# Filler matmuls on the tensor engine around the attention loop, routing tail and expert start

A Trainium2 kernel in raw Bass, reviewed for correctness before it was run.

## The reference

~~~python
import numpy as np
import jax
import jax.numpy as jnp
def _softmax(x, axis=-1):
    return jax.nn.softmax(x, axis=axis)
def _gelu(x):
    return jax.nn.gelu(x, approximate=True)
def _silu(x):
    return jax.nn.silu(x)
def _sigmoid(x):
    return jax.nn.sigmoid(x)
def _layernorm(x, axis=-1, eps=1e-05):
    m = jnp.mean(x, axis=axis, keepdims=True)
    v = jnp.var(x, axis=axis, keepdims=True)
    return (x - m) / jnp.sqrt(v + eps)
def _scatter_add(tgt, idx, src, axis=0):
    return tgt.at[idx].add(src)
def _segment_sum(src, seg, n):
    return jax.ops.segment_sum(src, seg, n)
kernel_name = 'mk_seq_preln_d2_jaxref_r8_aaabb5'
def setup_inputs(seed: int=0):
    np.random.seed(seed)
    _w = jnp.asarray
    def _L0_attn_setup():
        import jax, jax.numpy as jnp
        import numpy as np
        D_MODEL = 256
        D_INNER = 256
        D_XB = 128
        D_STATE = 128
        NHEADS = D_INNER // D_STATE
        NKV = D_XB // D_STATE
        NREP = NHEADS // NKV
        D_CONV = 4
        CHUNK = 128
        INTER = 1024
        EPS = 1e-05
        BATCH, SEQ = (2, 256)
        def _rmsnorm(x, w, eps=EPS):
            v = jnp.mean(x * x, axis=-1, keepdims=True)
            return x * jax.lax.rsqrt(v + eps) * w
        def _segsum(x):
            T = x.shape[-1]
            cs = jnp.cumsum(x, axis=-1)
            seg = cs[..., :, None] - cs[..., None, :]
            mask = jnp.tril(jnp.ones((T, T), bool))
            return jnp.where(mask, seg, -jnp.inf)
        def _ssd(X, dA, Bm, Cm, chunk):
            b, l, h, p = X.shape
            c = l // chunk
            X = X.reshape(b, c, chunk, h, p)
            Bm = Bm.reshape(b, c, chunk, h, -1)
            Cm = Cm.reshape(b, c, chunk, h, -1)
            dA = dA.reshape(b, c, chunk, h).transpose(0, 3, 1, 2)
            dA_cs = jnp.cumsum(dA, axis=-1)
            L = jnp.exp(_segsum(dA))
            Y_diag = jnp.einsum('bclhn,bcshn,bhcls,bcshp->bclhp', Cm, Bm, L, X)
            decay_states = jnp.exp(dA_cs[..., -1:] - dA_cs)
            states = jnp.einsum('bcshn,bhcs,bcshp->bchpn', Bm, decay_states, X)
            states = jnp.concatenate([jnp.zeros_like(states[:, :1]), states], axis=1)
            chunk_decay = jnp.exp(_segsum(jnp.pad(dA_cs[..., -1], ((0, 0), (0, 0), (1, 0)))))
            new_states = jnp.einsum('bhzc,bchpn->bzhpn', chunk_decay, states)
            prev_states = new_states[:, :-1]
            Y_off = jnp.einsum('bclhn,bchpn,bhcl->bclhp', Cm, prev_states, jnp.exp(dA_cs))
            return (Y_diag + Y_off).reshape(b, l, h, p)
        key = jax.random.key(seed)
        ks = jax.random.split(key, 8)
        conv_dim = 2 * D_XB + D_INNER
        proj_dim = 2 * D_INNER + 2 * D_XB + NHEADS
        g = lambda k, shape, sc: jax.random.normal(k, shape, jnp.float32) * sc
        return {'hidden_states': jax.random.normal(ks[0], (BATCH, SEQ, D_MODEL), jnp.float32), 'ln1_w': jnp.ones((D_MODEL,), jnp.float32), 'W_in': g(ks[1], (D_MODEL, proj_dim), 0.02), 'conv_w': g(ks[2], (D_CONV, conv_dim), 0.2), 'conv_b': jnp.zeros((conv_dim,), jnp.float32), 'dt_bias': jnp.log(jnp.expm1(jnp.linspace(0.001, 0.1, NHEADS))).astype(jnp.float32), 'A_log': jnp.log(jnp.linspace(1.0, 16.0, NHEADS)).astype(jnp.float32), 'D': jnp.ones((NHEADS,), jnp.float32), 'norm_w': jnp.ones((D_INNER,), jnp.float32), 'W_out': g(ks[3], (D_INNER, D_MODEL), 0.02), 'ln2_w': jnp.ones((D_MODEL,), jnp.float32), 'w1': g(ks[4], (D_MODEL, INTER), 0.02), 'w3': g(ks[5], (D_MODEL, INTER), 0.02), 'w2': g(ks[6], (INTER, D_MODEL), 0.02)}
    _L0_attn_in = _L0_attn_setup()
    def _L0_ffn_setup():
        import math
        import jax, jax.numpy as jnp
        import numpy as np
        DIM = 256
        RANK = 8
        B, T = (4, 512)
        def _orthogonal(key, n):
            a = jax.random.normal(key, (n, n), dtype=jnp.float32)
            q, r = jnp.linalg.qr(a)
            q = q * jnp.sign(jnp.diagonal(r))[None, :]
            return q
        key = jax.random.key(seed)
        kx, kf = jax.random.split(key)
        x = jax.random.normal(kx, (B, T, DIM), dtype=jnp.float32)
        fkeys = jax.random.split(kf, RANK)
        factors = jnp.stack([_orthogonal(fkeys[r], DIM) * (r + 1) ** (-0.5) for r in range(RANK)])
        bias = jnp.zeros((DIM,), dtype=jnp.float32)
        return {'x': x, 'factors': factors, 'bias': bias}
    _L0_ffn_in = _L0_ffn_setup()
    def _L1_attn_setup():
        import jax, jax.numpy as jnp
        import numpy as np
        IGNORE = -100000.0
        key = jax.random.key(seed)
        ks = jax.random.split(key, 5)
        b, s, d_model = (4, 256, 256)
        n_q, n_kv, d_head = (32, 8, 64)
        std = 0.02
        return {'normalized_resid_pre': jax.random.normal(ks[0], (b, s, d_model), jnp.float32), 'W_Q': jax.random.normal(ks[1], (n_q, d_model, d_head), jnp.float32) * std, 'W_K': jax.random.normal(ks[2], (n_kv, d_model, d_head), jnp.float32) * std, 'W_V': jax.random.normal(ks[3], (n_kv, d_model, d_head), jnp.float32) * std, 'W_O': jax.random.normal(ks[4], (n_kv, d_head, d_model), jnp.float32) * std}
    _L1_attn_in = _L1_attn_setup()
    def _L1_ffn_setup():
        import jax, jax.numpy as jnp
        import numpy as np
        E, TOP_K, H, I = (8, 2, 256, 704)
        key = jax.random.key(seed)
        k1, k2, k3, k4, k5 = jax.random.split(key, 5)
        s = 0.02
        return {'hidden_states': jax.random.normal(k1, (2, 128, H), dtype=jnp.float32), 'gate_w': jax.random.normal(k2, (E, H), dtype=jnp.float32) * s, 'w1': jax.random.normal(k3, (E, I, H), dtype=jnp.float32) * s, 'w3': jax.random.normal(k4, (E, I, H), dtype=jnp.float32) * s, 'w2': jax.random.normal(k5, (E, H, I), dtype=jnp.float32) * s}
    _L1_ffn_in = _L1_ffn_setup()
    _d = {'L0_attn_hidden_states': _L0_attn_in['hidden_states'], 'L0_attn_ln1_w': _L0_attn_in['ln1_w'], 'L0_attn_W_in': _L0_attn_in['W_in'], 'L0_attn_conv_w': _L0_attn_in['conv_w'], 'L0_attn_conv_b': _L0_attn_in['conv_b'], 'L0_attn_dt_bias': _L0_attn_in['dt_bias'], 'L0_attn_A_log': _L0_attn_in['A_log'], 'L0_attn_D': _L0_attn_in['D'], 'L0_attn_norm_w': _L0_attn_in['norm_w'], 'L0_attn_W_out': _L0_attn_in['W_out'], 'L0_attn_ln2_w': _L0_attn_in['ln2_w'], 'L0_attn_w1': _L0_attn_in['w1'], 'L0_attn_w3': _L0_attn_in['w3'], 'L0_attn_w2': _L0_attn_in['w2'], 'L0_ffn_factors': _L0_ffn_in['factors'], 'L0_ffn_bias': _L0_ffn_in['bias'], 'L1_attn_W_Q': _L1_attn_in['W_Q'], 'L1_attn_W_K': _L1_attn_in['W_K'], 'L1_attn_W_V': _L1_attn_in['W_V'], 'L1_attn_W_O': _L1_attn_in['W_O'], 'L1_ffn_gate_w': _L1_ffn_in['gate_w'], 'L1_ffn_w1': _L1_ffn_in['w1'], 'L1_ffn_w3': _L1_ffn_in['w3'], 'L1_ffn_w2': _L1_ffn_in['w2']}
    _x0 = _d['L0_attn_hidden_states']
    _d['L0_attn_hidden_states'] = jax.random.normal(jax.random.fold_in(jax.random.key(seed), 1), (1, 1024, 256), dtype=_x0.dtype)
    del _x0
    return _d
def reference(L0_attn_hidden_states, L0_attn_ln1_w, L0_attn_W_in, L0_attn_conv_w, L0_attn_conv_b, L0_attn_dt_bias, L0_attn_A_log, L0_attn_D, L0_attn_norm_w, L0_attn_W_out, L0_attn_ln2_w, L0_attn_w1, L0_attn_w3, L0_attn_w2, L0_ffn_factors, L0_ffn_bias, L1_attn_W_Q, L1_attn_W_K, L1_attn_W_V, L1_attn_W_O, L1_ffn_gate_w, L1_ffn_w1, L1_ffn_w3, L1_ffn_w2):
    def _L0_attn_ref(hidden_states, ln1_w, W_in, conv_w, conv_b, dt_bias, A_log, D, norm_w, W_out, ln2_w, w1, w3, w2):
        import jax, jax.numpy as jnp
        import numpy as np
        D_MODEL = 256
        D_INNER = 256
        D_XB = 128
        D_STATE = 128
        NHEADS = D_INNER // D_STATE
        NKV = D_XB // D_STATE
        NREP = NHEADS // NKV
        D_CONV = 4
        CHUNK = 128
        INTER = 1024
        EPS = 1e-05
        BATCH, SEQ = (2, 256)
        def _rmsnorm(x, w, eps=EPS):
            v = jnp.mean(x * x, axis=-1, keepdims=True)
            return x * jax.lax.rsqrt(v + eps) * w
        def _segsum(x):
            T = x.shape[-1]
            cs = jnp.cumsum(x, axis=-1)
            seg = cs[..., :, None] - cs[..., None, :]
            mask = jnp.tril(jnp.ones((T, T), bool))
            return jnp.where(mask, seg, -jnp.inf)
        def _ssd(X, dA, Bm, Cm, chunk):
            b, l, h, p = X.shape
            c = l // chunk
            X = X.reshape(b, c, chunk, h, p)
            Bm = Bm.reshape(b, c, chunk, h, -1)
            Cm = Cm.reshape(b, c, chunk, h, -1)
            dA = dA.reshape(b, c, chunk, h).transpose(0, 3, 1, 2)
            dA_cs = jnp.cumsum(dA, axis=-1)
            L = jnp.exp(_segsum(dA))
            Y_diag = jnp.einsum('bclhn,bcshn,bhcls,bcshp->bclhp', Cm, Bm, L, X)
            decay_states = jnp.exp(dA_cs[..., -1:] - dA_cs)
            states = jnp.einsum('bcshn,bhcs,bcshp->bchpn', Bm, decay_states, X)
            states = jnp.concatenate([jnp.zeros_like(states[:, :1]), states], axis=1)
            chunk_decay = jnp.exp(_segsum(jnp.pad(dA_cs[..., -1], ((0, 0), (0, 0), (1, 0)))))
            new_states = jnp.einsum('bhzc,bchpn->bzhpn', chunk_decay, states)
            prev_states = new_states[:, :-1]
            Y_off = jnp.einsum('bclhn,bchpn,bhcl->bclhp', Cm, prev_states, jnp.exp(dA_cs))
            return (Y_diag + Y_off).reshape(b, l, h, p)
        b, l, _ = hidden_states.shape
        res = hidden_states
        h = _rmsnorm(hidden_states, ln1_w)
        zxbcdt = h @ W_in
        splits = np.cumsum([D_INNER, D_XB, D_XB, D_INNER]).tolist()
        z, xv, Bv, Cv, dt = jnp.split(zxbcdt, splits, axis=-1)
        xBC = jnp.concatenate([xv, Bv, Cv], axis=-1)
        xp = jnp.pad(xBC, ((0, 0), (D_CONV - 1, 0), (0, 0)))
        conv = sum((xp[:, k:k + l, :] * conv_w[k] for k in range(D_CONV))) + conv_b
        xBC = jax.nn.silu(conv)
        xv, Bv, Cv = jnp.split(xBC, [D_XB, 2 * D_XB], axis=-1)
        xh = jnp.repeat(xv.reshape(b, l, NKV, D_STATE), NREP, axis=2)
        Bh = jnp.repeat(Bv.reshape(b, l, NKV, D_STATE), NREP, axis=2)
        Ch = Cv.reshape(b, l, NHEADS, D_STATE)
        dt = jax.nn.softplus(dt + dt_bias)
        a = -jnp.exp(A_log)
        dA = dt * a
        X = xh * dt[..., None]
        y = _ssd(X, dA, Bh, Ch, CHUNK)
        y = y + D[None, None, :, None] * xh
        y = y.reshape(b, l, D_INNER)
        y = _rmsnorm(y * jax.nn.silu(z), norm_w)
        h = y @ W_out
        h = res + h
        res2 = h
        h = _rmsnorm(h, ln2_w)
        h = jax.nn.silu(h @ w1) * (h @ w3) @ w2
        return res2 + h
    def _L0_ffn_ref(x, factors, bias):
        import math
        import jax, jax.numpy as jnp
        import numpy as np
        DIM = 256
        RANK = 8
        B, T = (4, 512)
        def _orthogonal(key, n):
            a = jax.random.normal(key, (n, n), dtype=jnp.float32)
            q, r = jnp.linalg.qr(a)
            q = q * jnp.sign(jnp.diagonal(r))[None, :]
            return q
        rank = factors.shape[0]
        mixed = jnp.einsum('btd,rde->bte', x, factors)
        mixed = mixed / math.sqrt(rank) + bias
        return mixed
    def _L1_attn_ref(normalized_resid_pre, W_Q, W_K, W_V, W_O):
        import jax, jax.numpy as jnp
        import numpy as np
        IGNORE = -100000.0
        x = normalized_resid_pre
        b, s, _ = x.shape
        n_kv, d_head = (W_K.shape[0], W_K.shape[2])
        n_q = W_Q.shape[0]
        g = n_q // n_kv
        q = jnp.einsum('bpd,hdk->bphk', x, W_Q)
        k = jnp.einsum('bpd,ndk->bpnk', x, W_K)
        v = jnp.einsum('bpd,ndk->bpnk', x, W_V)
        gq = q.reshape(b, s, n_kv, g, d_head).transpose(0, 1, 3, 2, 4)
        scores = jnp.einsum('bqgnh,bknh->bnqk', gq, k) / jnp.sqrt(jnp.float32(d_head))
        causal = jnp.triu(jnp.ones((s, s), dtype=bool), k=1)
        scores = jnp.where(causal, IGNORE, scores)
        pattern = jax.nn.softmax(scores, axis=-1)
        z = jnp.einsum('bknh,bnqk->bqnh', v, pattern)
        attn_out = jnp.einsum('bqnh,nhd->bqd', z, W_O)
        return attn_out
    def _L1_ffn_ref(hidden_states, gate_w, w1, w3, w2):
        import jax, jax.numpy as jnp
        import numpy as np
        E, TOP_K, H, I = (8, 2, 256, 704)
        orig_shape = hidden_states.shape
        x = hidden_states.reshape(-1, H)
        T = x.shape[0]
        router_logits = x @ gate_w.T
        probs = jax.nn.softmax(router_logits, axis=-1)
        topk_vals, topk_idx = jax.lax.top_k(probs, TOP_K)
        topk_vals = topk_vals / jnp.sum(topk_vals, axis=-1, keepdims=True)
        combine = jnp.zeros((T, E), dtype=x.dtype)
        combine = combine.at[jnp.arange(T)[:, None], topk_idx].add(topk_vals)
        g = jnp.einsum('th,eih->tei', x, w1)
        u = jnp.einsum('th,eih->tei', x, w3)
        a = jax.nn.silu(g) * u
        y = jnp.einsum('tei,ehi->teh', a, w2)
        out = jnp.einsum('te,teh->th', combine, y)
        return out.reshape(orig_shape)
    x = L0_attn_hidden_states
    x = x + _L0_attn_ref(_layernorm(x, axis=-1), L0_attn_ln1_w, L0_attn_W_in, L0_attn_conv_w, L0_attn_conv_b, L0_attn_dt_bias, L0_attn_A_log, L0_attn_D, L0_attn_norm_w, L0_attn_W_out, L0_attn_ln2_w, L0_attn_w1, L0_attn_w3, L0_attn_w2)
    x = x + _L0_ffn_ref(_layernorm(x, axis=-1), L0_ffn_factors, L0_ffn_bias)
    x = x + _L1_attn_ref(_layernorm(x, axis=-1), L1_attn_W_Q, L1_attn_W_K, L1_attn_W_V, L1_attn_W_O)
    x = x + _L1_ffn_ref(_layernorm(x, axis=-1), L1_ffn_gate_w, L1_ffn_w1, L1_ffn_w3, L1_ffn_w2)
    return x
_drawn_inputs = setup_inputs
def setup_inputs(seed=0):
    import zlib
    import numpy as np
    out = dict(_drawn_inputs(seed))
    spreads = {'L0_attn_ln1_w': (1.0, 0.2),
     'L0_attn_conv_b': (0.0, 0.1),
     'L0_attn_D': (1.0, 0.6),
     'L0_attn_norm_w': (1.0, 0.2),
     'L0_attn_ln2_w': (1.0, 0.6),
     'L0_ffn_bias': (0.0, 0.1)}
    factors = {'L0_attn_dt_bias': 8.0,
     'L0_attn_A_log': 8.0,
     'L0_attn_w1': 3.056,
     'L0_attn_w3': 3.011,
     'L0_attn_w2': 3.011,
     'L1_attn_W_Q': 8.0,
     'L1_attn_W_K': 8.0,
     'L1_attn_W_V': 8.0,
     'L1_attn_W_O': 8.0,
     'L1_ffn_gate_w': 6.842,
     'L1_ffn_w1': 6.034,
     'L1_ffn_w3': 5.946,
     'L1_ffn_w2': 5.966}
    for name, (base, spread) in spreads.items():
        noise = np.random.default_rng([zlib.crc32(name.encode()), seed]).standard_normal(out[name].shape)
        drawn = base * np.exp(spread * noise) if base else spread * noise
        out[name] = jnp.asarray(drawn.astype(out[name].dtype))
    for name, factor in factors.items():
        out[name] = (out[name] * factor).astype(out[name].dtype)
    return out
~~~

## The kernel before

This version passed the check below.

Parts that the change does not touch are left out, as marked.

~~~python
from contextlib import ExitStack
import numpy as np
import concourse.bass as bass
from concourse import mybir
F32 = mybir.dt.float32
F32R = mybir.dt.float32r
BF16 = mybir.dt.bfloat16
I32 = mybir.dt.int32
U32 = mybir.dt.uint32
ALU = mybir.AluOpType
ACT = mybir.ActivationFunctionType
AX_X = mybir.AxisListType.X
P = 128
T = 1024
TT = T // P
D = 256
KD = D // P
GT = 4
GROUPS = TT // GT
GW = GT * P
EPS = 1e-5
H_SSD = 2
N_IN = 770
CONV_BLOCKS = 4
TAPS = 4
FF = 1024
FB = FF // P
RANK = 8
HEADS = 8
DH = 64
QH = 32 // HEADS
QKV = HEADS * DH
QB = QKV // P
E = 8
I = 704
IH = I // 2
IB = (I + P - 1) // P
ILAST = I - (IB - 1) * P
TOP = 2
TILES_MAX = TOP * T // P + E - 1
SLOT_TILES = E * TT + 1
SLOT_W = D + 4
MASK = -1.0e30
C_LN1, C_NORM, C_LN2, C_CONVW, C_CONVB, C_DTB, C_ALOG, C_D = 0, 2, 4, 6, 22, 26, 28, 30
N_SMALL = 32
C_IDENT, C_LE, C_GT, C_LT, C_ONES, C_NEGS, C_NEGA, C_IOTA = 0, 128, 256, 384, 512, 640, 768, 896
C_TOKEN = C_IOTA + 24
N_CONST = C_TOKEN + TT + 1
def build(nc, x_in, small_in, const_in, w_in, w_out, f_w13, f_w2, factors, ffn_bias, wq, wk, wv, wo,
          gate, m_w1, m_w3, m_w2, m_w2t, out):
    slots_in = nc.dram_tensor("expert_in", [SLOT_TILES * P, SLOT_W], F32, kind="Internal").ap()
    with ExitStack() as ctx:
        def sb(name, cols, dt=F32):
            return ctx.enter_context(nc.sbuf_tensor(name, [P, cols], dt))
        def sem(name):
            return ctx.enter_context(nc.semaphore(name))
# ... lines 57 to 64 left out
        def overlay(name, below, cols):
            with ExitStack() as scope:
                if below:
                    scope.enter_context(nc.sbuf_tensor(name + "_below", [P, below], F32))
                return scope.enter_context(nc.sbuf_tensor(name, [P, cols], F32R))
        K_AT = 2 * E * KD * I - QB * T
        k_hi = view(overlay("k_hi", K_AT, QB * T), 0, QB, T)
        R_AT = K_AT - 2 * QB * P
        FAC_AT = -(-KD * N_IN // 8) * 8
        WQ_AT = FAC_AT + RANK * KD * D
# ... lines 75 to 77 left out
        A_AT = WQ_AT + QH * KD * QKV + 2 * KD * T
# ... lines 79 to 136 left out
        gate_t = sb("gate_sb", KD * E); gate_sb = view(gate_t, 0, KD, E)
        ident_b = sb("ident_b", P, BF16)
        neg_s = sb("neg_s", H_SSD * P, BF16)
        neg_a = sb("neg_a", P, BF16)
        stats_t = sb("stats", TT * 6); stats = view(stats_t, 0, TT, 6)
# ... lines 142 to 177 left out
        with nc.sbuf_tensor("rows", [P, 2 * TT * D + KD * T + TT * SLOT_W], F32) as rows_t:
# ... lines 179 to 192 left out
        ps = ctx.enter_context(nc.psum_tensor("ps", [P, 8, 512], F32))
# ... lines 194 to 250 left out
        FILLS = GROUPS * 12
        W_PARTS = ((0, 0), (1, 0), (0, 1))
        PARTS = ((0, 0), (0, 1), (1, 0))
# ... lines 254 to 264 left out
        PAIRS = HEADS // 2
        STEPS = TT * PAIRS
# ... lines 267 to 270 left out
        WIDE = GT * HEADS
        def pT_banks(u):
            return 4 if u >= WIDE else 4 + u % 2
        def score_banks(u):
            m, h = divmod(u, 2)
            return 2 * h if m // PAIRS >= GT else 2 * (m % 2) + h
        def score_row(u):
            at = score_banks(u)
# ... lines 279 to 282 left out
        PH_MIX, PH_FFN, PH_FAC, PH_ATT, PH_MOE = range(5)
        NORMS = [(PH_MIX, 0), (PH_MIX, 1), (PH_FFN, 0), (PH_FFN, 1), (PH_FAC, 0), (PH_ATT, 0), (PH_FAC, 1), (PH_ATT, 1)]
# ... lines 285 to 291 left out
        IN_FILLS = [(g, fb) for g in range(GROUPS) for fb in range(2, 6)] + [(g, fb) for g in range(GROUPS)
                                                                            for fb in range(2)]
        LAST = TILES_MAX - 1
        @block.sync
        def _(sp):
# ... lines 297 to 330 left out
            for e in range(below_k, E):
                pairs_over = -(-(E * KD * I + (e + 1) * KD * I - K_AT) // T)
                sp.wait_ge(s_sc, (TT - 1) * HEADS + 2 * min(pairs_over, PAIRS))
                sp.dma_start(ew3[:, e], m_w3[:, e]).then_inc(s_e13, 16)
            sp.wait_ge(s_sc, TT * HEADS)
# ... lines 336 to 365 left out
        def _(pool):
# ... lines 367 to 452 left out
            def split_queries(m):
                i, pair = divmod(m, PAIRS)
                if m >= PAIRS:
                    pool.wait_ge(s_sc, 2 * (m - PAIRS) + 2)
                q = qT[:, pair, i * P:(i + 1) * P]
                nc.gpsimd.tensor_copy(q_hi[:, pair, :], q).then_inc(s_qhi, 1)
# ... lines 459 to 501 left out
            pool.wait_ge(s_out, (TT + 1) * 16)
            return_rows(0, 0, first=True)
            return_rows(1, 1)
            with pool.Fori(1, LAST // 2) as j:
# ... lines 506 to 509 left out
        def _(act):
# ... lines 511 to 530 left out
            def projected(q):
                g, fb = IN_FILLS[q]
                act.wait_ge(s_proj, q + 1)
                bank = ps[:, 2 + q % 4, :]
                if fb < 2:
                    last = nc.scalar.activation(zs[:, fb, g * GW:(g + 1) * GW], bank, ACT.Silu)
                else:
                    c = fb - 2
                    nc.scalar.copy(xpad[:, c, TAPS - 1 + g * GW:TAPS - 1 + (g + 1) * GW], bank)
                    last = nc.scalar.activation(
                        cv[:, c, g * GW:(g + 1) * GW], bank, ACT.Identity,
                        scale=small[:, C_CONVW + 4 * c + 3:C_CONVW + 4 * c + 4],
                        bias=small[:, C_CONVB + c:C_CONVB + c + 1])
# ... lines 544 to 661 left out
            for m in range(STEPS + 6):
                i, rel = divmod(m, PAIRS)
                wide = 2 * m > WIDE
                if rel == 1 and i >= 2:
# ... lines 666 to 719 left out
            for b in range(2):
                slot_tile_hi(b, b)
            next_weights(0, first=True)
            def body(i, b, first=False):
                slot_tile_hi(i + 2, b)
                expert_aT(i, b)
                next_weights(i + 1)
                expert_y(i, b, first)
            body(0, 0, first=True)
            body(1, 1, first=True)
            with act.Fori(1, LAST // 2 - 1) as j:
                for b in range(2):
# ... lines 732 to 739 left out
        def _(dve):
# ... lines 741 to 745 left out
            V = nc.vector
# ... lines 747 to 806 left out
            dve.wait_ge(s_const, 16)
            V.tensor_copy(ident_b[:, :], ident)
            for h in range(H_SSD):
                V.tensor_copy(neg_s[:, h * P:(h + 1) * P], cst[:, C_NEGS:C_NEGS + P])
            V.tensor_copy(neg_a[:, :], cst[:, C_NEGA:C_NEGA + P]).then_inc(s_cbf, 1)
            dve.wait_ge(s_small, 16)
# ... lines 813 to 994 left out
            def row_max(u):
                dve.wait_ge(s_sc, u + 1)
                V.tensor_reduce(nmax[:, u:u + 1], score_row(u), AX_X, ALU.max, negate=True).then_inc(s_max, 1)
            def probs_feature_major(u):
                w = (u // HEADS + 1) * P - 512
# ... lines 1000 to 1010 left out
            def attended_normalised(i):
                dve.wait_ge(s_inv, i + 1)
                dve.wait_ge(s_pv, (i + 1) * PAIRS)
                if i >= 1:
                    dve.wait_ge(s_ao, i)
# ... lines 1016 to 1030 left out
            def route_max(t):
                dve.wait_ge(s_lg, t + 1)
                V.tensor_reduce(rs[0][:, t:t + 1], ps[:, 6 + t % 2, D:D + E], AX_X, ALU.max,
                                negate=True).then_inc(s_lmax, 1)
            def route_choice(t):
                dve.wait_ge(s_lexp, t + 1)
# ... lines 1037 to 1063 left out
            for m in range(STEPS + 6):
                i, rel = divmod(m, PAIRS)
                wide = WIDE < 2 * m <= 2 * STEPS
                if wide:
# ... lines 1068 to 1074 left out
                    row_max(2 * m + 1)
                if wide:
                    probs_feature_major(2 * m - 1)
                if rel == 0 and 1 <= i <= TT:
                    reciprocals(i - 1)
                if rel == 2 and 1 <= i <= TT:
                    attended_normalised(i - 1)
                if rel == 3 and 1 <= i <= TT:
                    add_attention(i - 1)
                    route_variance(i - 1)
                if rel == 0 and i >= 2:
                    route_max(i - 2)
                if rel == 1 and i >= 2:
                    route_tail(i - 2)
                    route_slots(i - 2)
            link(V.tensor_scalar(rs[8], iota[:, 0:E], float(P), None, ALU.mult))
            link(V.scalar_tensor_tensor(rs[9], iota[:, 0:E], -float(T), base_e[:, TT, :], ALU.mult, ALU.add))
            link(V.tensor_tensor(prob_e, rs[9].unsqueeze(2).broadcast_to([P, E, TT]),
                                 rs[8].unsqueeze(1).broadcast_to([P, E, TT]), ALU.is_gt))
            link(V.tensor_reduce(rs[9], prob_e, AX_X, ALU.add))
            link(V.tensor_tensor_scan(rs[8], cst[:, C_ONES:C_ONES + E], rs[9], 0.0, ALU.mult, ALU.add))
            link(V.tensor_tensor(ecmp, iota.unsqueeze(2).broadcast_to([P, 24, E]),
                                 rs[8].unsqueeze(1).broadcast_to([P, 24, E]), ALU.is_ge))
            link(V.tensor_reduce(eid_f, ecmp, AX_X, ALU.add))
            link(V.tensor_tensor(ecmp, ecmp, rs[9].unsqueeze(1).broadcast_to([P, 24, E]), ALU.mult))
            first_tile = bias_sb[:, 192:216]
            link(V.tensor_reduce(first_tile, ecmp, AX_X, ALU.add))
            V.tensor_scalar(eid[:, :], eid_f, float(E - 1), None, ALU.min).then_inc(s_eid, 1)
            link(V.scalar_tensor_tensor(first_tile, eid_f, float(TT), first_tile, ALU.mult, ALU.subtract))
            link(V.tensor_tensor(first_tile, first_tile, iota, ALU.add))
            V.tensor_scalar(region[:, :], first_tile, float(SLOT_TILES - 1), None, ALU.min).then_inc(s_table, 1)
            def expert_act(i, b):
                dve.wait_ge(s_esg, i + 1)
                dve.wait_ge(s_eu, i + 1)
                V.tensor_tensor(ea[:, b, 0:I], eg, lin_cols, ALU.mult).then_inc(s_ea, 1)
            def expert_xT(i, b):
                dve.wait_ge(s_xhi, i + 1)
                V.tensor_tensor(xsT[1][b], ps[:, 7, 0:D].rearrange("p (k t) -> p k t", k=KD), xsT[0][b].bitcast(F32),
                                ALU.subtract).then_inc(s_exT, 1)
                now = bass.ds(i, 1)
                V.tensor_copy(dest[:, now], xs[:, b, D:D + 1])
                V.tensor_scalar(w_first[:, now], xs[:, b, D + 1:D + 2], eid_f[:, now], xs[:, b, D + 2:D + 3],
                                ALU.is_equal, ALU.mult)
                V.tensor_scalar(w_second[:, now], xs[:, b, D + 1:D + 2], eid_f[:, now], xs[:, b, D + 3:D + 4],
                                ALU.not_equal, ALU.mult).then_inc(s_dest, 1)
            def weights_lo(i, w, e):
                dve.wait_ge(s_whi[w], i + 1)
                hi, lo = (a[:, :, w * I:(w + 1) * I] for a in split_w)
                V.tensor_tensor(lo, expert_w(e, w), hi.bitcast(F32), ALU.subtract).then_inc(s_wlo[w], 1)
            def expert_of(i):
                return nc.vector.value_load(eid[0:1, bass.ds(i, 1)], min_val=0, max_val=E - 1)
            def slot_tails(i, b, first=False):
                dve.wait_ge(s_dest, i + 1)
                if not first:
                    dve.wait_ge(s_eys, 16 * (i - 1))
                now = bass.ds(i, 1)
                V.tensor_copy(dest_now[:, b:b + 1], dest[:, now])
                V.tensor_tensor(w_now[:, b:b + 1], w_first[:, now], w_second[:, now], ALU.add).then_inc(s_now, 1)
            def expert_aT(i, b):
                dve.wait_ge(s_eat, i + 1)
                V.tensor_copy(eaT[:, b, 4:6, :].rearrange("p a b -> p (a b)"), ps[:, 5, 0:2 * P]).then_inc(s_ead, 1)
            dve.wait_ge(s_pt, TT * HEADS)
            V.memset(ea[:, :, I:], 0.0).then_inc(s_eapad, 1)
            dve.wait_ge(s_eid, 1)
            e = expert_of(0)
            weights_lo(0, 0, e)
            expert_xT(0, 0)
            weights_lo(0, 1, e)
            expert_xT(1, 1)
            expert_act(0, 0)
            e = expert_of(1)
            for w in range(2):
                weights_lo(1, w, e)
            def body(i, b, first=False):
                e = expert_of(i + 2)
                expert_xT(i + 2, b)
                expert_aT(i, b)
                slot_tails(i, b, first)
                expert_act(i + 1, 1 - b)
                for w in range(2):
                    weights_lo(i + 2, w, e)
            body(0, 0, first=True)
            body(1, 1, first=True)
            with dve.Fori(1, LAST // 2 - 1) as j:
                for b in range(2):
                    body(2 * j + b, b)
            body(LAST - 2, 0)
            expert_aT(LAST - 1, 1)
            expert_act(LAST, 0)
            slot_tails(LAST - 1, 1)
            expert_aT(LAST, 0)
            slot_tails(LAST, 0)
        @block.tensor
        def _(pe):
            mm = nc.tensor.matmul
            def transposes(ph, g):
                before = norms_to(ph, g) - 1
                if before:
                    pe.wait_ge(s_hT, before)
                lo_before = sum(p in (PH_FFN, PH_ATT) for p, _ in NORMS[:before])
                if lo_before:
                    pe.wait_ge(s_hTlo, lo_before)
                for t in range(g * GT, (g + 1) * GT):
                    pe.wait_ge(s_hh, GT * before + t % GT + 1)
                    for k in range(KD):
                        last = nc.tensor.transpose(ps[:, k, (t % GT) * P:(t % GT + 1) * P],
                                                   hh[:, t, k * P:(k + 1) * P], ident)
                last.then_inc(s_tr, 1)
            pe.wait_ge(s_ident, 16)
            transposes(PH_MIX, 0)
            pe.wait_ge(s_win, 16)
            for q, (g, fb) in enumerate(IN_FILLS):
                if q < 2 * CONV_BLOCKS and q % CONV_BLOCKS == 0:
                    pe.wait_ge(s_hT, g + 1)
                if q == 2:
                    transposes(PH_MIX, 1)
                if q == CONV_BLOCKS:
                    for t in range(TT):
                        for k in range(KD):
                            last = mm(ps[:, 6, 64 + H_SSD * t:64 + H_SSD * (t + 1)], hT[:, k, t * P:(t + 1) * P],
                                      win_sb[:, k, 6 * P:], start=(k == 0), stop=(k == KD - 1))
                    last.then_inc(s_dtp, 1)
                if q >= 4:
                    pe.wait_ge(s_evac, q - 3)
                for k in range(KD):
                    last = mm(ps[:, 2 + q % 4, :], win_sb[:, k, fb * P:(fb + 1) * P],
                              hT[:, k, g * GW:(g + 1) * GW], start=(k == 0), stop=(k == KD - 1))
                last.then_inc(s_proj, 1)
            pe.wait_ge(s_const, 16)
            pe.wait_ge(s_dtv, 4)
            da = dts_t[:, 16:32]
            mm(ps[:, 6, 0:16], gt_m, da, start=True, stop=True)
            mm(ps[:, 6, 16:32], ones, da, start=True, stop=True).then_inc(s_decp, 1)
            def front(c):
                cols = slice(c * P, (c + 1) * P)
                if c == 0:
                    pe.wait_ge(s_cbf, 1)
                    pe.wait_ge(s_evac, len(IN_FILLS))
                if c in (0, GT):
                    pe.wait_ge(s_xbc, (c // GT + 1) * CONV_BLOCKS)
                if c >= 1:
                    pe.wait_ge(s_tok, c)
                for k in range(2):
                    last = nc.tensor.transpose(ps[:, 0, k * P:(k + 1) * P], cv[:, k, cols], ident)
                last.then_inc(s_front_tr, 1)
                pe.wait_ge(s_ramp, c + 1)
                if c >= 1:
                    pe.wait_ge(s_exp, c)
                rmp = ramp[:, c % 2]
                mm(ps[:, 2, 0:2 * P], gt_m, rmp, start=True, stop=False)
                mm(ps[:, 2, 0:2 * P], ident_b[:, :], neg_s[:, :], start=False, stop=True)
                mm(ps[:, 2, 2 * P:4 * P], ones, rmp, start=True, stop=True).then_inc(s_front_seg, 1)
                if c >= 1:
                    pe.wait_ge(s_mt, c)
                mm(ps[:, 1, 0:2 * P], cv[:, 1, cols], cv[:, 2:4, cols], start=True, stop=True).then_inc(s_front_g, 1)
            def back(c):
                b = c % 2
                if c >= 1:
                    pe.wait_ge(s_state, c)
                if c < TT - 1:
                    pe.wait_ge(s_ddx, c + 1)
                    mm(ps[:, 5, 0:2 * P], tok[:, b, P:2 * P], ddx[:, b], start=True, stop=True).then_inc(s_st, 1)
                pe.wait_ge(s_mt, c + 1)
                if c >= 2:
                    pe.wait_ge(s_yg, c - 1)
                last = mm(ps[:, 3 + b, 0:2 * P], tok[:, b, 0:P], mt[:, b], start=True, stop=(c == 0))
                if c:
                    pe.wait_ge(s_ce, c)
                    for h in range(H_SSD):
                        last = mm(ps[:, 3 + b, h * P:(h + 1) * P], state[:, b, h], ce[:, b, h * P:(h + 1) * P],
                                  start=False, stop=(h == 1))
                last.then_inc(s_y, 1)
            def square_sum(c):
                pe.wait_ge(s_sq, c + 1)
                for h in range(H_SSD):
                    last = mm(ps[:, 7, c:c + 1], sq[:, c % 2, h * P:(h + 1) * P], ones[:, 0:1],
                              start=(h == 0), stop=(h == 1))
                last.then_inc(s_ss, 1)
            front(0)
            for c in range(TT):
                if c < TT - 1:
                    front(c + 1)
                back(c)
                if c:
                    square_sum(c - 1)
            square_sum(TT - 1)
            pe.wait_ge(s_wn, KD)
            for t in range(TT):
                for k in range(KD):
                    last = mm(mixer_bank(t), yg[:, k, t * P:(t + 1) * P], wout_sb[:, k, :],
                              start=(k == 0), stop=(k == KD - 1))
                last.then_inc(s_mo, 1)
            transposes(PH_FFN, 0)
            def mixing(g):
                pe.wait_ge(s_fsum, 1)
                pe.wait_ge(s_hT, norms_to(PH_FAC, g))
                for t in range(g * GT, (g + 1) * GT):
                    for k in range(KD):
                        last = mm(mixing_bank(t), hT[:, k, t * P:(t + 1) * P], mixed_w[:, k, :],
                                  start=(k == 0), stop=(k == KD - 1))
                    last.then_inc(s_mx, 1)
            pe.wait_ge(s_ffnw, 32)
            pe.wait_ge(s_r2, TT)
            for g in range(GROUPS):
                pe.wait_ge(s_hT, norms_to(PH_FFN, g))
                for f in range(FB):
# ... lines 1281 to 1284 left out
                    for w in range(2):
                        for part, (pw, ph) in enumerate(W_PARTS):
                            if f == 0 and ph:
                                pe.wait_ge(s_hTlo, g + 1)
                            for k in range(KD):
                                last = mm(ps[:, 2 + 2 * w + q % 2, :],
                                          fw13_split[pw][:, w * KD + k, f * P:(f + 1) * P],
                                          hT_split[ph][:, k, g * GW:(g + 1) * GW],
# ... lines 1293 to 1295 left out
                for t in range(g * GT, (g + 1) * GT):
# ... lines 1297 to 1303 left out
                    for part, (pw, pa) in enumerate(W_PARTS):
                        if t % GT == 0 and pa:
                            pe.wait_ge(s_alo, (g + 1) * FB)
                        for f in range(FB):
                            last = mm(ps[:, 6 + t % 2, 0:D], ffn_a[pa][:, f, (t % GT) * P:(t % GT + 1) * P],
                                      fw2_split[pw][:, f, :], start=(part == 0 and f == 0),
                                      stop=(part == 2 and f == FB - 1))
                    last.then_inc(s_fo, 1)
            transposes(PH_ATT, 0)
            pe.wait_ge(s_pwlo, 3)
            for q in range(GROUPS * 12):
                g, j = divmod(q, 12)
                if q == 1:
                    transposes(PH_FAC, 1)
                if q == 3:
                    mixing(1)
                if q == 9:
                    transposes(PH_ATT, 1)
                if j == 0:
                    pe.wait_ge(s_hT, norms_to(PH_ATT, g))
                if q == 0:
                    pe.wait_ge(s_x2, GT)
                if q == 4:
                    pe.wait_ge(s_x1, TT)
                if q >= 6:
                    if is_k(q - 6) or q % 2:
                        pe.wait_ge(s_qd, vector_fills(q - 6))
                    else:
                        pe.wait_ge(s_qa, scalar_fills(q - 6))
                bank = ps[:, 2 + q % 6, :]
                for part, (pw, ph) in enumerate(W_PARTS):
                    if j == 0 and ph:
                        pe.wait_ge(s_hTlo, GROUPS + g + 1)
                    for k in range(KD):
                        ends = dict(start=(part == 0 and k == 0), stop=(part == 2 and k == KD - 1))
                        if j < 8:
                            at = k * QKV + (j % 4) * P
                            last = mm(bank, qkv_w[pw][:, j // 4, at:at + P], hT_split[ph][:, k, g * GW:(g + 1) * GW],
                                      **ends)
                        else:
                            t = g * GT + j - 8
                            last = mm(bank, hT_split[ph][:, k, t * P:(t + 1) * P],
                                      qkv_w[pw][:, 2, k * QKV:(k + 1) * QKV], **ends)
                last.then_inc(s_qkv, 1)
            pe.wait_ge(s_qa, scalar_fills(FILLS - GT - 1))
            pe.wait_ge(s_qd, vector_fills(FILLS - GT - 1))
            def scores(m):
                i, pair = divmod(m, PAIRS)
                if i >= GT:
                    pe.wait_ge(s_pr, 2 * m)
                elif m >= 2:
                    pe.wait_ge(s_pr, 2 * (m - 1))
                pe.wait_ge(s_qs, m + 1)
                banks = [score_banks(2 * m + h) for h in range(2)]
                diag, c = i // GT, (i % GT) * P
                for h in range(2):
                    mm(ps[:, banks[h] + diag, c:c + P], ident_b[:, :], neg_a[:, :], start=True, stop=True, skip_group_check=True)
                for part, (q, k) in enumerate(((q_hi, k_hi), (q_lo, k_hi), (q_hi, k_lo))):
                    for a in range(diag + 1):
                        w = min((i + 1) * P - a * 512, 512)
                        for h in range(2):
                            half = slice(h * DH, (h + 1) * DH)
                            last = mm(ps[:, banks[h] + a, 0:w], q[half, pair, :], k[half, pair, a * 512:a * 512 + w],
                                      start=(part == 0 and a < diag), stop=(part == 2), skip_group_check=True)
                            if part == 2 and a == diag:
                                last.then_inc(s_sc, 1)
            def probs_transposed(u):
                i, n = divmod(u, HEADS)
                pe.wait_ge(s_pr, u + 1)
                if u >= WIDE:
                    pe.wait_ge(s_pT, u)
                    if u > WIDE:
                        pe.wait_ge(s_pTv, u - WIDE)
                elif u >= 2:
                    pe.wait_ge(s_pT, u - 1)
                for j in range(i + 1):
                    last = nc.tensor.transpose(ps[:, pT_banks(u) + j // 4, (j % 4) * P:(j % 4 + 1) * P],
                                               probs[u % 4][:, j * P:(j + 1) * P], ident)
                last.then_inc(s_pt, 1)
            def attended(m):
                i, pair = divmod(m, PAIRS)
                pe.wait_ge(s_pT, 2 * m + 2)
                if 2 * m >= WIDE:
                    pe.wait_ge(s_pTv, 2 * m + 2 - WIDE)
                if pair == 0 and i >= 1:
                    pe.wait_ge(s_inv, i)
                for j in range(i + 1):
                    for h in range(2):
                        n = 2 * pair + h
                        last = mm(ps[h * DH:(h + 1) * DH, 6 + i % 2, pair * P:(pair + 1) * P],
                                  v_sb[:, j, n * DH:(n + 1) * DH], pT[(2 * m + h) % 4][:, j * P:(j + 1) * P],
                                  start=(j == 0), stop=(j == i))
                last.then_inc(s_pv, 1)
            def reciprocals_transposed(i):
                pe.wait_ge(s_pinv, i + 1)
                if i >= 1:
                    pe.wait_ge(s_cnt_read, i)
                for pair in range(PAIRS):
                    last = nc.tensor.transpose(ps[:, 6 + (i + 1) % 2, pair * P:(pair + 1) * P],
                                               inv_cols[:, pair * P:(pair + 1) * P], ident)
                last.then_inc(s_inv_tr, 1)
            def attention_out(i):
                pe.wait_ge(s_zT, i + 1)
                for c in range(QB):
                    last = mm(ps[:, 6 + i % 2, 0:D], zT[:, c, :], wo_sb[:, c, :], start=(c == 0), stop=(c == QB - 1))
                last.then_inc(s_ao, 1)
            pe.wait_ge(s_wo, 16)
            def route_transposed(i):
                pe.wait_ge(s_hh, TT * PH_MOE + i + 1)
                for k in range(KD):
                    last = nc.tensor.transpose(ps[:, 6 + i % 2, k * P:(k + 1) * P], hh[:, i, k * P:(k + 1) * P], ident)
                last.then_inc(s_rT, 1)
            def route_logits(i):
                pe.wait_ge(s_rTc, i + 1)
                for k in range(KD):
                    last = mm(ps[:, 6 + i % 2, D:D + E], routed_T[:, i % 2, k * P:(k + 1) * P], gate_sb[:, k, :],
                              start=(k == 0), stop=(k == KD - 1))
                last.then_inc(s_lg, 1)
            def route_counts(i):
                pe.wait_ge(s_chosen, i + 1)
                mm(ps[:, 6 + i % 2, D + E:D + 2 * E], lt_m, chosen[:, i, :], start=True, stop=True)
                mm(ps[:, 6 + i % 2, D + 2 * E:D + 3 * E], ones, chosen[:, i, :], start=True, stop=True).then_inc(s_cnt, 1)
            pe.wait_ge(s_gate, 32)
            for m in range(STEPS + 6):
                i, rel = divmod(m, PAIRS)
                if m < STEPS:
                    scores(m)
                if m == 1:
                    pe.wait_ge(s_qa, scalar_fills(FILLS - 1))
                    pe.wait_ge(s_qd, vector_fills(FILLS - 1))
                if rel == 2 and 1 <= i <= TT:
                    reciprocals_transposed(i - 1)
                if rel == 3 and 1 <= i <= TT:
                    attention_out(i - 1)
                if rel == 0 and i >= 2:
                    route_transposed(i - 2)
                if 1 <= m <= WIDE // 2:
                    probs_transposed(2 * m - 2)
                if 1 <= m <= STEPS:
                    probs_transposed(2 * m - 1)
                if rel == 1 and i >= 2:
                    route_counts(i - 2)
                if 2 <= m <= STEPS + 1:
                    attended(m - 2)
                if rel == 0 and i >= 2:
                    route_logits(i - 2)
                if WIDE // 2 <= m < STEPS:
                    probs_transposed(2 * m)
            def expert_x(i, b):
                pe.wait_ge(s_xs[b], 8 * (i - b) + 16)
                for k in range(KD):
                    last = nc.tensor.transpose(ps[:, 7, k * P:(k + 1) * P], xs[:, b, k * P:(k + 1) * P], ident)
                last.then_inc(s_ext, 1)
            def expert_up(i, b):
                pe.wait_ge(s_exT, i + 1)
                for a in range(3):
                    if a < 2:
                        pe.wait_ge(s_wlo[a], i + 1)
                    c0, c1 = a * 512, min((a + 1) * 512, 2 * I)
                    for k in range(KD):
                        for px, pw in PARTS:
                            last = mm(up_flat[:, c0:c1], xsT[px][b][:, k, :], split_w[pw][:, k, c0:c1],
                                      start=(k == 0 and px == pw), stop=(k == KD - 1 and px == 1))
                    if a:
                        last.then_inc((s_eg, s_eu)[a - 1], 1)
            def expert_aT(i, b):
                pe.wait_ge(s_ea, i + 1)
                for c in range(IB):
                    last = nc.tensor.transpose(ps[:, 4 + c // 4, (c % 4) * P:(c % 4 + 1) * P],
                                               ea[:, b, c * P:(c + 1) * P], ident)
                last.then_inc(s_eat, 1)
            def expert_down(i, b, first=False):
                e = nc.tensor.value_load(eid[0:1, bass.ds(i, 1)], min_val=0, max_val=E - 1)
                pe.wait_ge(s_eaa, i + 1)
                pe.wait_ge(s_ead, i + 1)
                if not first:
                    pe.wait_ge(s_eyc, i)
                we = ew2[:, bass.ds(e, 1), :].rearrange("p e (c n) -> p (e c) n", c=IB)
                for c in range(IB):
                    last = mm(ps[:, 6, 0:D], eaT[:, b, c, :], we[:, c, :], start=(c == 0), stop=(c == IB - 1))
                last.then_inc(s_ey, 1)
            pe.wait_ge(s_e13, 2 * E * 16)
            pe.wait_ge(s_table, 1)
            expert_x(0, 0)
            pe.wait_ge(s_exT, 1)
            expert_x(1, 1)
            expert_up(0, 0)
            pe.wait_ge(s_e2, (E + 1) * 16)
            pe.wait_ge(s_w2pad, 1)
            pe.wait_ge(s_eapad, 1)
            def body(i, b, first=False):
                pe.wait_ge(s_exT, i + 2)
                expert_x(i + 2, b)
                expert_aT(i, b)
                expert_up(i + 1, 1 - b)
                expert_down(i, b, first)
            body(0, 0, first=True)
            body(1, 1)
            with pe.Fori(1, LAST // 2 - 1) as j:
                for b in range(2):
                    body(2 * j + b, b)
            body(LAST - 2, 0)
            expert_aT(LAST - 1, 1)
            expert_up(LAST, 0)
            expert_down(LAST - 1, 1)
            expert_aT(LAST, 0)
            expert_down(LAST, 0)
def constants():
    c = np.zeros((P, N_CONST), np.float32)
    r = np.arange(P)
    c[:, C_IDENT:C_IDENT + P] = np.eye(P)
    c[:, C_LE:C_LE + P] = r[:, None] <= r[None, :]
    c[:, C_GT:C_GT + P] = r[:, None] > r[None, :]
    c[:, C_LT:C_LT + P] = r[:, None] < r[None, :]
    c[:, C_ONES:C_ONES + P] = 1.0
    c[:, C_NEGS:C_NEGS + P] = np.where(r[None, :] < r[:, None], MASK, 0.0)
    c[:, C_NEGA:C_NEGA + P] = np.where(r[None, :] > r[:, None], MASK, 0.0)
    c[:, C_IOTA:C_IOTA + 24] = np.arange(24)[None, :]
    c[:, C_TOKEN:C_TOKEN + TT + 1] = np.arange(TT + 1)[None, :] * P + r[:, None]
    return c
def kernel(**inputs):
    import concourse.bacc as bacc
    from concourse.bass_utils import run_bass_kernel_spmd as run
    a = {k: np.asarray(v) for k, v in inputs.items()}
    def cols(v, n):
        return v.reshape(n, P).T
    def chunks(w):
        return w.reshape(w.shape[0] // P, P, w.shape[1]).transpose(1, 0, 2)
    small = np.concatenate(
        [cols(a["L0_attn_ln1_w"], 2), cols(a["L0_attn_norm_w"], 2), cols(a["L0_attn_ln2_w"], 2),
         a["L0_attn_conv_w"].reshape(TAPS, CONV_BLOCKS, P).transpose(2, 1, 0).reshape(P, -1),
         cols(a["L0_attn_conv_b"], CONV_BLOCKS)]
        + [np.broadcast_to(a[n][None, :], (P, H_SSD)) for n in ("L0_attn_dt_bias", "L0_attn_A_log", "L0_attn_D")],
        axis=1)
    heads_q = a["L1_attn_W_Q"].reshape(HEADS, QH, KD, P, DH).transpose(3, 1, 2, 0, 4).reshape(P, QH, KD * QKV)
    def heads(w):
        return w.reshape(HEADS, KD, P, DH).transpose(2, 1, 0, 3).reshape(P, KD, QKV)
    def expert_up(w):
        return w.transpose(2, 0, 1).reshape(KD, P, E, I).transpose(1, 2, 0, 3).reshape(P, E, KD * I)
    w2 = a["L1_ffn_w2"].transpose(0, 2, 1)
    full = (IB - 1) * P
    data = {
        "x_in": a["L0_attn_hidden_states"].reshape(T, D),
        "small_in": small,
        "const_in": constants(),
# ... lines 1549 to 1566 left out
    for name, v in data.items():
        v = np.ascontiguousarray(v)
        arrays[name] = v
        args.append(nc.dram_tensor(name, v.shape, mybir.dt.from_np(v.dtype), kind="ExternalInput").ap())
    out = nc.dram_tensor("out", (T + P, D), F32, kind="ExternalOutput").ap()
# ... lines 1572 to 1575 left out
~~~

## The change

The tensor engine's clock drops when it sits idle, so the change gives it harmless work in stretches where it would only wait on other engines. A helper `keep_busy(n, bank)` multiplies the bf16 identity by the bf16 mask into a PSUM bank that holds nothing live at that point. It is called in the first steps of the attention loop on bank 7, and on bank 0 ahead of the last attention output, the last routing steps and the first expert tile. Nothing reads the results, and each bank is overwritten by its next real user.

~~~diff
--- before.py
+++ after.py
@@ -1166,8 +1166,11 @@
             slot_tails(LAST, 0)
         @block.tensor
         def _(pe):
             mm = nc.tensor.matmul
+            def keep_busy(n, bank):
+                for _ in range(n):
+                    mm(ps[:, bank, 0:H_SSD * P], ident_b[:, :], neg_s[:, :], start=True, stop=True)
             def transposes(ph, g):
                 before = norms_to(ph, g) - 1
                 if before:
                     pe.wait_ge(s_hT, before)
@@ -1402,14 +1405,18 @@
                     last = nc.tensor.transpose(ps[:, 6 + (i + 1) % 2, pair * P:(pair + 1) * P],
                                                inv_cols[:, pair * P:(pair + 1) * P], ident)
                 last.then_inc(s_inv_tr, 1)
             def attention_out(i):
+                if i == TT - 1:
+                    keep_busy(8, 0)
                 pe.wait_ge(s_zT, i + 1)
                 for c in range(QB):
                     last = mm(ps[:, 6 + i % 2, 0:D], zT[:, c, :], wo_sb[:, c, :], start=(c == 0), stop=(c == QB - 1))
                 last.then_inc(s_ao, 1)
             pe.wait_ge(s_wo, 16)
             def route_transposed(i):
+                if i == TT - 1:
+                    keep_busy(16, 0)
                 pe.wait_ge(s_hh, TT * PH_MOE + i + 1)
                 for k in range(KD):
                     last = nc.tensor.transpose(ps[:, 6 + i % 2, k * P:(k + 1) * P], hh[:, i, k * P:(k + 1) * P], ident)
                 last.then_inc(s_rT, 1)
@@ -1419,16 +1426,20 @@
                     last = mm(ps[:, 6 + i % 2, D:D + E], routed_T[:, i % 2, k * P:(k + 1) * P], gate_sb[:, k, :],
                               start=(k == 0), stop=(k == KD - 1))
                 last.then_inc(s_lg, 1)
             def route_counts(i):
+                if i == TT - 1:
+                    keep_busy(14, 0)
                 pe.wait_ge(s_chosen, i + 1)
                 mm(ps[:, 6 + i % 2, D + E:D + 2 * E], lt_m, chosen[:, i, :], start=True, stop=True)
                 mm(ps[:, 6 + i % 2, D + 2 * E:D + 3 * E], ones, chosen[:, i, :], start=True, stop=True).then_inc(s_cnt, 1)
             pe.wait_ge(s_gate, 32)
             for m in range(STEPS + 6):
                 i, rel = divmod(m, PAIRS)
                 if m < STEPS:
                     scores(m)
+                if 1 <= m < PAIRS + 2:
+                    keep_busy(3, 7)
                 if m == 1:
                     pe.wait_ge(s_qa, scalar_fills(FILLS - 1))
                     pe.wait_ge(s_qd, vector_fills(FILLS - 1))
                 if rel == 2 and 1 <= i <= TT:
@@ -1449,8 +1460,10 @@
                     route_logits(i - 2)
                 if WIDE // 2 <= m < STEPS:
                     probs_transposed(2 * m)
             def expert_x(i, b):
+                if isinstance(i, int) and i == 0:
+                    keep_busy(64, 0)
                 pe.wait_ge(s_xs[b], 8 * (i - b) + 16)
                 for k in range(KD):
                     last = nc.tensor.transpose(ps[:, 7, k * P:(k + 1) * P], xs[:, b, k * P:(k + 1) * P], ident)
                 last.then_inc(s_ext, 1)
~~~

## The check

The check is the build for the chip, then a run in the instruction-level simulator with its race detector on. The run must end, and the outputs must be finite and agree with the reference within bounds. The ways it can end:

A. it passes
B. a data race: two accesses to the same memory (SBUF, PSUM or DRAM) that nothing orders, a PSUM bank conflict among them
C. a semaphore race: a wait that different increments can meet, or an increment or clear that is not ordered with a wait and can change what the wait sees
D. deadlock or hang: instructions wait on each other for ever, whether the build finds the cycle, the simulator stops, or the run times out
E. NaN or inf turns up in an output or on the way
F. wrong values: finite, but they differ from the reference by more than the check allows
G. a read of memory that was never written or still holds another tile's data, or an access out of bounds
H. the build refuses the kernel: no space, an operand or instruction that the hardware rules do not allow, or a check of the builder such as low-precision accumulation
I. the chip stops the program with an error

## The review, before the run

The motive is sound: the Trainium skill's page "TensorE: Matmul & The Clock Gate" says an idle array falls back to half clock. No semaphore is added, so correctness depends only on the operands and on whether each target bank is free.

**Operands.** `ident_b` and `neg_s` are separate `sb` tensors. Vector writes them once, and the tensor engine already waited on `s_cbf` in `front(0)`. The lines shown never rewrite them. The same shapes and dtypes are already used in `front`. The products are 0 or about -1e30, so they are finite.

**Bank 0, `attention_out(7)`, `route_transposed(7)`, `route_counts(7)`.** PAIRS is 4 and STEPS is 32, so these run at m = 35, 36 and 37.
- The last live data in bank 0 is the score row u = 62, read by `row_max` and by the exponential.
- At m = 32 `probs_transposed(63)` waits `s_pr` for 64, so those reads are over.
- Transposed probabilities use banks 4 and 5, and attention and routing use 6 and 7. Safe.

**Bank 0, `expert_x(0, 0)`.** The `isinstance` test keeps the fillers out of the hardware loop, and the other calls pass 1, 2 and up. `expert_up(0, 0)` later opens banks 0 to 2 with its own `start`. Same engine, program order. Safe.

**Written bits.** Each filler is `start=True, stop=True`. No accumulation group is open in bank 7 at m = 1..5, nor in bank 0 from m = 35. The next users start fresh groups or transposes.

**Bank 7, m = 1..5, later side.** `attended` for row 0 uses bank 6. The first real write to bank 7 is `reciprocals_transposed(0)` at m = 6, on the same engine. Safe.

**Bank 7, earlier side.** This place deserves the least trust.
- The projection loop fills `ps[:, 2 + q % 6, :]` for q = 0..23. Fills 20, 21, 22 and 23 (the value tiles of group 1) land in banks 4, 5, 6 and 7.
- Fill 23 is odd. By the reuse rule `if is_k(q - 6) or q % 2` it is evacuated by vector and counted in `s_qd`.
- The waits before the loop are `scalar_fills(FILLS - GT - 1)` and `vector_fills(FILLS - GT - 1)`, that is through fill 19. They release banks 2 and 3 for `scores(1)`, but not banks 4 to 7.
- The wait that covers fill 23 is `pe.wait_ge(s_qd, vector_fills(FILLS - 1))` under `if m == 1`. The change puts `keep_busy(3, 7)` above it.

At m = 1 the order is therefore `scores(1)`, three writes to `ps[:, 7, 0:256]`, and only then the wait for vector to finish reading bank 7.

`scores(0)` and `scores(1)` wait only on `s_qs`, since `s_pr` is waited on from m = 2. `s_qs` follows the query split, which begins on gpsimd from `qT`. For rows below 4 that data comes from group 0's fills and needs nothing from fill 23.

The low part of the split is not shown. If vector did it after all its fills, `s_qs` would close the gap. But then the old `s_qd` wait at m = 1 would have been redundant. Its position suggests that the first scores were meant to overlap the last value evacuations.

The result is an unordered tensor write against a vector read of the same bank and columns. The skill's PSUM page calls two engines in one bank and quadrant a collision. If the write came first, value tile 7 would also be corrupted. For m = 2..5 the wait has already passed. Starting the fillers at m = 2, or moving the call below the wait, would close the gap.

**Deadlock and build.** No wait or increment is added and no new operand form appears.

Chances: A 0.22, B 0.68, C 0.01, D 0.01, E 0.01, F 0.04, G 0.01, H 0.01, I 0.01.

Forecast: B

## The result

The version failed with a data race.

~~~text
PsumBankConflict: PSUM bank conflict (core 0): DVE READ(ps) and the earlier PE WRITE(ps) both use PSUM bank 7, partitions 0-31, and nothing orders them: the earlier instruction is PE instruction #778 and engine DVE is only synchronized with PE instructions through #759. Two engines may not access one 2048-byte PSUM bank within the same 32-partition quadrant at the same time, reads included and whether or not their bytes overlap (here partitions 0-127 on PE and 0-127 on DVE): the bank is one single-ported RAM per partition and the hardware does not arbitrate. On trn2 the NEFF runs to completion and NRT reports TRAINIUM_NC_ERROR_TYPE_PSUM_COLLISION (NRT_EXEC_COMPLETED_WITH_ERR, code 1004), a colliding read can return corrupted data and a colliding Activation or DVE write is mostly dropped; measured for every pairing of a PE write, an Activation read or write and a DVE read or write in one block, clean across quadrants and across banks. Order the two with a semaphore wait, or put them on different banks. (neuron-cc's scheduler fences such pairs, in a pass concourse does not run; Tile serializes the accesses to each PSUM bank.)
Prior Instruction I-4286 :  PE Matmult out=[dt.float32@ps_set+3584:[[4096, 128], [1, 256]]] in=[dt.bfloat16@neg_s_set:[[256, 128], [1, 256]], dt.bfloat16@ident_b_set:[[128, 128], [1, 128]]] start_tensor_calc=True stop_tensor_calc=True tile_size=(128, 128) tile_position=(0, 0) 
Current Instruction I-2269 : DVE TensorScalarPtr wait:S[qkv]>=24 out=[dt.float32@mid_set+11776:[[12288, 128], [1, 512]]] in=[dt.float32@ps_set+3584:[[4096, 128], [1, 512]], 1] op0=AluOpType.mult reverse0=False op1=AluOpType.bypass reverse1=False apply_transpose=False is_tensor_scalar_addr=False is_scalar_tensor_tensor=False is_tensor_tensor_scan=False negate_second_output=False  update:S[qkv_vector]++1
~~~

## The repair

A later version passed the same check. Against the failing version:

~~~diff
--- before.py
+++ after.py
@@ -1431,23 +1431,23 @@
                     keep_busy(14, 0)
                 pe.wait_ge(s_chosen, i + 1)
                 mm(ps[:, 6 + i % 2, D + E:D + 2 * E], lt_m, chosen[:, i, :], start=True, stop=True)
                 mm(ps[:, 6 + i % 2, D + 2 * E:D + 3 * E], ones, chosen[:, i, :], start=True, stop=True).then_inc(s_cnt, 1)
             pe.wait_ge(s_gate, 32)
             for m in range(STEPS + 6):
                 i, rel = divmod(m, PAIRS)
                 if m < STEPS:
                     scores(m)
-                if 1 <= m < PAIRS + 2:
-                    keep_busy(3, 7)
                 if m == 1:
                     pe.wait_ge(s_qa, scalar_fills(FILLS - 1))
                     pe.wait_ge(s_qd, vector_fills(FILLS - 1))
+                if 1 <= m < PAIRS + 2:
+                    keep_busy(3, 7)
                 if rel == 2 and 1 <= i <= TT:
                     reciprocals_transposed(i - 1)
                 if rel == 3 and 1 <= i <= TT:
                     attention_out(i - 1)
                 if rel == 0 and i >= 2:
                     route_transposed(i - 2)
                 if 1 <= m <= WIDE // 2:
                     probs_transposed(2 * m - 2)
                 if 1 <= m <= STEPS:
~~~

## Which parts matter

Each of these was run through the same check:

- only the part of the repair at lines 1440 to 1441 (from `if 1 <= m < PAIRS + 2:`) of the failing version: passed the check
- only the part of the repair at lines 1445 to 1445 (from `if rel == 2 and 1 <= i <= TT:`) of the failing version: failed with a data race, as before

## Why

The fault is where the bank 7 filler sits in the attention loop. At trip m = 1 the tensor engine runs these in order:

- `scores(m)`
- `if 1 <= m < PAIRS + 2:` with `keep_busy(3, 7)`
- `if m == 1:` with `pe.wait_ge(s_qd, vector_fills(FILLS - 1))`

Bank 7 was last filled by the projection loop. `FILLS` is 24, and the last fill is q = 23, which goes to `ps[:, 2 + q % 6, :]` = 2 + 5 = bank 7. With g = 1 and j = 11 it is the value tile of t = 7. The vector engine must copy it out, and the `s_qd` wait under `m == 1` is what tells the tensor engine that this copy has finished. The waits before the loop, with `FILLS - GT - 1`, reach only fill 19. So the fillers write the bank before the wait that frees it.

The tool message matches field by field. `ps_set+3584` is 7 × 512, bank 7. The reader waits `S[qkv]>=24`, the count after fill 23, and updates `qkv_vector`. The writer reads `neg_s_set` and `ident_b_set` and writes 256 columns, as `keep_busy` does. At m = 0 and m = 1, `diag` is 0, so each `scores` call issues 2 mask matmuls and 3 × 2 score matmuls, 8 in all. Two calls and three fillers make 8 + 8 + 3 = 19, and 778 − 759 = 19. This fits #759 being the last matmul of fill 23 and #778 the third filler, if only matmuls carry numbers.

The checker calls the write the earlier instruction. At this read the vector engine is synchronized with the tensor engine through #759; its wait is on `s_qkv`, which says fill 23 is done and nothing about the fillers. The tensor engine, for its part, has not yet waited for the read.

The version before had no such write. After fill 23, `scores(0)` and `scores(1)` use banks 0 to 3. The next write to bank 7 is `reciprocals_transposed(0)` at m = 6, long after the `s_qd` wait.

The repair moves the same two filler lines below the two waits. The tensor engine now issues them only after `s_qd` has counted the copy of fill 23. The trips m = 2 to 5 follow in program order. This is a real cure: the read is ordered before the write, and nothing is hidden from the checker.

The partial runs separate the two halves. Removing the early call alone passes, though it also drops all bank 7 fillers. Adding the call below the waits while the early one stays fails as before. So the early position is the fault that the check found, and the full repair's pass shows that the check accepts the later position.

The bank 0 fillers in `attention_out`, `route_transposed`, `route_counts` and `expert_x` are unchanged in the passing version and have nothing to do with it.

Two points stay open. The output check was not reached, so the size of any error in the result is not shown. Starting the original call at m = 2 should also work, since the wait has then passed; not run.

## On a chip

Yes, it could do harm. The Trainium skill's page "PSUM — Partial Sum Buffer" and the tool message both say that two engines in one bank and quadrant at once raise PSUM_COLLISION (status 1004) and that the read can return wrong data. By the code, even without an exact overlap in time, a filler that lands before the copy replaces columns 0 to 255 of value tile 7 with 0 or about -1e30; how often a chip would hit either case is not shown.

## The review in hindsight

The review was right. The deciding step was to work out the bank of every late fill, "Fills 20, 21, 22 and 23 (the value tiles of group 1) land in banks 4, 5, 6 and 7", and then compare the reach of the two sets of waits: fill 19 before the loop, fill 23 only under `if m == 1`. Placing `keep_busy(3, 7)` between `scores(1)` and that wait gave the engines, the bank and the columns that the tool later printed.

It also cleared the bank 0 fillers, three as a group and `expert_x` on its own, and these survive unchanged in the passing version.

One doubt stayed open because the query split is partly left out: whether `s_qs` already implied the end of fill 23's copy. The review argued from the position of the old wait that it did not. The run confirms this, since the tool found nothing that orders the pair.

## What to carry to other kernels

A matmul whose result nobody reads is still a write to a PSUM bank, so treat it as a new user of that bank. Find the bank's last access on each other engine, find the wait on the writing engine that covers it, and check that the new write comes after that wait; check the bank's next users as well. In a loop, do this for the first trip separately, because a wait that runs in one trip only protects what follows it. Here the run that left the old call in place and added a correctly placed one still failed: the early write itself has to be moved, dropped or ordered.
